# A change to a kernel

A Trainium2 kernel in Tile for eight cores. Each change is traced through the code before it is run; then its result is given, and at the end why.

## The inputs

From the reference program:

~~~python
kernel_name = 'mk_xattn_seq_d1_seqx_r4_088bf2'
~~~

The reference program's inputs, by name, type and shape, before any split over the cores:

~~~text
x: bfloat16 [8, 112, 320]
ctx_2048: bfloat16 [8, 375, 512]
fside_S_0: bfloat16 [112]
L0_xattn_W_q: bfloat16 [320, 320]
L0_xattn_W_k: bfloat16 [512, 320]
L0_xattn_W_v: bfloat16 [512, 320]
L0_xattn_W_k_ip: bfloat16 [512, 320]
L0_xattn_W_v_ip: bfloat16 [512, 320]
L0_xattn_W_out: bfloat16 [320, 320]
L0_xattn_b_out: bfloat16 [320]
~~~

## The kernel

This version passes the check below.

~~~python
import numpy as np
import ml_dtypes
from concourse import mybir
from concourse.libnrt import PhysicalAddress, get_dma_mask_from_physical, logical_to_physical_core_id
BF = mybir.dt.bfloat16
F32 = mybir.dt.float32
ACT = mybir.ActivationFunctionType
ALU = mybir.AluOpType
AX = mybir.AxisListType
ET = mybir.EngineType
S, C, T, E = 112, 320, 375, 512
H, DH, NT = 20, 16, 4
TX = T - NT
TP = 384
TCH = [(0, 128), (128, 128), (256, 115)]
TROW = [128, 128, 119]
COFF = [0, 128, 192]
CORES = ("core_a", "core_b", "hbm")
BANK = 2048
W4 = 4 * S
QP = W4 + 16
OP = 8 * S + 16
OCH = [(0, 0), (64, 64), (192, 0)]
G1H = 8
LO, HI = 1e-15, 1e15
IPLIM = 40.0
GC = 3 * H + H * NT
GOOD = int(np.float32(GC * S).view(np.int32))
def input_shard_spec():
    return {"x": (CORES, None, None), "ctx_2048": (CORES, None, None)}
def _consts():
    m = np.zeros((128, 10), np.float32)
    p = np.arange(128)
    m[:, 0] = 0.25 * ((p // 16) % 2 == 0)
    m[:, 1] = 0.25 * ((p // 16) % 2 == 1)
    m[p, 2 + p // 16] = 1.0
    return m
def kernel(tc, ins, outs):
    nc = tc.nc
    x, ctx, fs = ins["x"], ins["ctx_2048"], ins["fside_S_0"]
    wq, wk, wv = ins["L0_xattn_W_q"], ins["L0_xattn_W_k"], ins["L0_xattn_W_v"]
    wki, wvi, wo, bo = (ins["L0_xattn_W_k_ip"], ins["L0_xattn_W_v_ip"],
                        ins["L0_xattn_W_out"], ins["L0_xattn_b_out"])
    out = outs[0]
    cst_d = nc.inline_tensor(_consts().astype(ml_dtypes.bfloat16), name="cst")
    V, A, P, M = nc.vector, nc.scalar, nc.gpsimd, nc.tensor
    with tc.sbuf_pool(name="sb", bufs=1) as sb, tc.psum_pool(name="ps", bufs=1) as ps:
        def st(shape, dt, name):
            return sb.tile(shape, dt, name=name)
        cnt = [0]
        def pt(bank, shape, dt=F32):
            cnt[0] += 1
            return ps.tile(shape, dt, name=f"ps{cnt[0]}", tag=f"ps{cnt[0]}", offset=bank * BANK)
        cst = st([128, 10], BF, "cst_s")
        hm = st([128, 2], F32, "hm")
        ident = st([128, 128], BF, "ident")
        cx = st([128, 3, E], BF, "cx")
        xs = st([S, C], BF, "xs")
        wqs = st([128, 3, TP], BF, "wqs")
        wos = st([128, 3, C], BF, "wos")
        wks = st([128, 4, TP], BF, "wks")
        wvs = st([128, 4, C], BF, "wvs")
        wkis = st([128, 4, C], BF, "wkis")
        wvis = st([128, 4, C], BF, "wvis")
        fss = st([S, 1], BF, "fss")
        bos = st([1, C], BF, "bos")
        warm = st([128, 512], BF, "warm")
        tiny = st([128, 1], F32, "tiny")
        textT = st([128, 4, TP], BF, "textT")
        xT = st([128, 3, S], BF, "xT")
        qB = st([128, 2, 3, S], BF, "qB")
        kT = st([128, 3, TP], BF, "kT")
        G = st([128, 3, T], BF, "G")
        VA = st([128, 3, H, DH + 1 + NT], BF, "VA")
        ones = st([128, 128], BF, "ones")
        eall = st([128, 3, 3, OP], BF, "eall")
        pall = st([128, 5, 3, QP], BF, "pall")
        kB = st([128, 3, 32], BF, "kB")
        vB = st([128, 3, 80], BF, "vB")
        ipn = st([128, NT], F32, "ipn")
        ipr = st([128, NT], F32, "ipr")
        ipp = st([128, 2, 3, NT], F32, "ipp")
        gw = [st([128, T - i * 128], BF, f"gw{i}") for i in range(2)]
        gm = st([S, GC], BF, "gm")
        cl = st([S, H, 4], F32, "cl")
        bad = st([1, 1], F32, "bad")
        cnts = st([1, GC], F32, "cnts")
        en = [st([S, T], BF, f"en{i}") for i in range(2)]
        mx = st([S, H], F32, "mx")
        ipsq = st([128, 4, NT], BF, "ipsq")
        cm = st([128, H], F32, "cm")
        ipa = st([S, H, NT], F32, "ipa")
        vw = [st([128, C], BF, f"vw{g}") for g in range(2)]
        txt = st([S, H, DH], BF, "txt")
        pip = [st([S, 128], BF, f"pip{g}") for g in range(2)]
        fsf = st([S, 1], F32, "fsf")
        txtT = st([128, 3, S], BF, "txtT")
        pipT = [st([128, S], BF, f"pipT{g}") for g in range(2)]
        mine = st([S, C], BF, "mine")
        r4 = lambda w: w[:, :].rearrange("(c p) f -> p c f", p=128)
        for i, q in ((0, nc.sync), (1, nc.scalar), (2, nc.sync)):
            n = TROW[i]
            q.dma_start(out=cx[0:n, i, :], in_=ctx[0, i * 128:i * 128 + n, :])
        nc.scalar.dma_start(out=wks[:, :, 0:C], in_=r4(wk))
        nc.sync.dma_start(out=xs[:], in_=x[0])
        nc.sync.dma_start(out=cst[:], in_=cst_d[:, :])
        nc.sync.dma_start(out=wqs[:, 0:2, 0:C], in_=wq[0:256, :].rearrange("(c p) f -> p c f", p=128))
        nc.sync.dma_start(out=wqs[64:128, 2, 0:C], in_=wq[256:320, :])
        nc.sync.dma_start(out=wvs[:], in_=r4(wv))
        nc.sync.dma_start(out=wkis[:], in_=r4(wki))
        nc.sync.dma_start(out=wvis[:], in_=r4(wvi))
        nc.sync.dma_start(out=wos[:, 0, :], in_=wo[0:128, :])
        nc.sync.dma_start(out=wos[64:128, 1, :], in_=wo[128:192, :])
        nc.sync.dma_start(out=wos[:, 2, :], in_=wo[192:320, :])
        nc.sync.dma_start(out=fss[:], in_=fs[:].unsqueeze(1))
        nc.sync.dma_start(out=bos[:], in_=bo[:].unsqueeze(0))
        V.memset(warm[:], 0.0)
        V.memset(tiny[:], 1.0)
        P.memset(ident[:], 1.0)
        P.affine_select(ident[:], ident[:], pattern=[[-1, 128]], compare_op=ALU.is_equal, fill=0.0,
                        base=0, channel_multiplier=1)
        P.memset(textT[:, :, T:TP], 0.0)
        for i in range(2):
            P.memset(gw[i][:, 0:128], 1.0)
            P.memset(gw[i][:, 128:TX - i * 128], 2.0)
            P.memset(gw[i][:, TX - i * 128:], 1.0)
        P.memset(wqs[0:64, 2, :], 0.0)
        P.memset(ones[:], 1.0)
        P.memset(cm[:], -0.5)
        P.tensor_copy(hm[:], cst[:, 0:2])
        P.tensor_copy(wqs[:, :, C:], wqs[:, :, 256:C])
        P.tensor_copy(wks[:, :, C:], wks[:, :, 256:C])
        P.memset(VA[:, :, :, DH:DH + 1], 1.0)
        P.memset(eall[:, 0:2, :, 8 * S:], 0.0)
        P.memset(eall[:, 2, :, W4:W4 + 16], 0.0)
        P.memset(vB[:], 0.0)
        P.memset(pall[:, :, :, W4:], 0.0)
        P.memset(wos[0:64, 1, :], 0.0)
        P.memset(pip[0][:], 0.0)
        P.memset(pip[1][:], 0.0)
        P.memset(vw[0][:], 0.0)
        P.memset(vw[1][:], 0.0)
        with tc.manual_schedule(engines={ET.PE, ET.Activation, ET.DVE}):
            A.preload_act_table_set("natural_log_exp_and_others")
            A.activation(tiny[:], tiny[:], ACT.Exp)
            wp = pt(7, [128, 512])
            for _ in range(5):
                M.matmul(wp[:], lhsT=warm[:, 0:128], rhs=warm[:], start=True, stop=True)
            for i in range(3):
                n = TROW[i]
                p = pt(i, [128, 4, 128], BF)
                for c in range(4):
                    M.transpose(p[:, c, 0:n], cx[0:n, i, c * 128:(c + 1) * 128], ident[0:n, 0:n])
                (A.copy if i == 1 else V.tensor_copy)(textT[:, :, i * 128:i * 128 + n], p[:, :, 0:n])
            M.matmul(wp[:], lhsT=warm[:, 0:128], rhs=warm[:], start=True, stop=True)
            def cols(w, c, j):
                return w[:, c, 128 * j:128 * j + 128]
            def kt(j, b):
                p = pt(b, [128, TP])
                for c in range(4):
                    M.matmul(p[:], lhsT=cols(wks, c, j), rhs=textT[:, c, :], start=c == 0, stop=c == 3)
                (V.tensor_copy if j else A.copy)(kT[:, j, :], p[:])
            def gram(i, b):
                o, n = TCH[i]
                p = pt(b, [128, T - o])
                for c in range(4):
                    M.matmul(p[0:n, :], lhsT=textT[:, c, o:o + n], rhs=textT[:, c, o:T], start=c == 0, stop=c == 3)
                if i < 2:
                    V.tensor_tensor(G[0:n, i, o:], p[0:n, :], gw[i][0:n, :], ALU.mult)
                else:
                    V.tensor_copy(G[0:n, i, o:], p[0:n, :])
            def ipnorm():
                n2p = pt(2, [128, NT])
                for c in range(4):
                    M.matmul(n2p[:], lhsT=ones[:], rhs=ipsq[:, c, :], start=c == 0, stop=c == 3)
                V.tensor_scalar(ipn[:], n2p[:], 1e-24, 4.0, ALU.max, ALU.mult)
                P.tensor_tensor(ipr[:], ipn[:], cm[:, 0:NT], ALU.pow)
            def rnd(o, i):
                tt = [0, 0, 1, 1] if (o, i) == (2, 0) else [i] * 4
                p = pt(0, [128, 4, 512])
                rr = range(2, 4) if (o, i) == (2, 2) else range(4)
                for r in rr:
                    M.matmul(p[:, r, 0:2 * S].rearrange("p (e s) -> p e s", e=2),
                             lhsT=kT[32 * r:32 * r + 32, o, tt[r] * 128:tt[r] * 128 + 128],
                             rhs=qB[32 * r:32 * r + 32, :, o, :], start=True, stop=True)
                n = TCH[i][1]
                if o < 2:
                    d = eall[0:n, o, i, 0:8 * S].rearrange("p (r f) -> p r f", r=4)
                elif i == 0:
                    d = eall[0:n, o, 0:2, 0:W4].rearrange("p i (r f) -> p i r f", r=2)
                else:
                    d = eall[0:n, o, i, 0:W4].rearrange("p (r f) -> p r f", r=2)
                v = p[0:n, rr[0]:, 0:2 * S]
                A.activation(d, v.rearrange("p (i r) f -> p i r f", i=2) if (o, i) == (2, 0) else v, ACT.Exp)
            def vproj(i, b):
                o, n = TCH[i]
                p = pt(b, [128, C])
                for c in range(4):
                    M.matmul(p[0:n, :], lhsT=textT[:, c, o:o + n], rhs=wvs[:, c, :], start=c == 0, stop=c == 3)
                V.tensor_copy(VA[0:n, i, :, 0:DH], p[0:n, :].rearrange("p (h d) -> p h d", h=H))
                P.tensor_tensor(VA[0:n, i, :, DH + 1:], G[0:n, i, TX:].unsqueeze(1).broadcast_to([n, H, NT]),
                                ipr[0:n, :].unsqueeze(1).broadcast_to([n, H, NT]), ALU.mult)
            def eT(q, i, n):
                b = (q % 2) * W4
                return eall[0:n, q // 2, i, b:b + W4]
            def y(q, jj):
                oj, nj = TCH[jj]
                p = pt(4 + jj, [128, W4])
                for i in range(jj + 1):
                    n = TCH[i][1]
                    M.matmul(p[0:nj, :], lhsT=G[0:n, i, oj:oj + nj], rhs=eT(q, i, n), start=i == 0, stop=i == jj)
                V.tensor_tensor(pall[0:nj, q, jj, 0:W4], eT(q, jj, nj), p[0:nj, :], ALU.mult)
            def av(q, a, a0):
                for h in range(4):
                    b = (q % 2) * W4 + h * S
                    for i in range(3):
                        n = TCH[i][1]
                        M.matmul(a[:, a0 + h, 0:21], lhsT=eall[0:n, q // 2, i, b:b + 128], rhs=VA[0:n, i, 4 * q + h, :], start=i == 0, stop=i == 2)
            def nn(q, a, a0, ii=(0, 1, 2)):
                for h in range(4):
                    for i in ii:
                        n = TCH[i][1]
                        M.matmul(a[:, a0 + h, 21:22], lhsT=pall[0:n, q, i, h * S:h * S + 128], rhs=ones[0:n, 0:1], start=i == 0, stop=i == 2)
            def ipproj():
                p = pt(7, [128, 2, 3, NT])
                for g, w in ((0, wkis), (1, wvis)):
                    for j in range(3):
                        o = OCH[j][0] if g else COFF[j]
                        for c in range(4):
                            M.matmul(p[:, g, j, :], lhsT=w[:, c, o:o + 128], rhs=textT[:, c, TX:T], start=c == 0, stop=c == 3)
                V.tensor_copy(ipp[:], p[:])
                for j in range(3):
                    for g in range(2):
                        lo = OCH[j][1] if g else 0
                        nh = (128 - lo) // 16
                        c0 = 4 * (OCH[j][0] + lo) // 16
                        d = vB[lo:128, j, c0:c0 + nh * NT] if g else kB[:, j, :]
                        h0 = 2 + lo // 16
                        P.tensor_tensor(
                            d.rearrange("p (h m) -> p h m", m=NT),
                            ipp[lo:128, g, j, :].unsqueeze(1).broadcast_to([128 - lo, nh, NT]),
                            cst[lo:128, h0:h0 + nh].unsqueeze(2).broadcast_to([128 - lo, nh, NT]), ALU.mult)
            def ipscore():
                p = pt(7, [S, H * NT])
                for j in range(3):
                    k0 = 16 if j == 2 else 0
                    for e in range(2):
                        M.matmul(p[:, 32 * j:32 * j + 32 - k0], lhsT=qB[:, e, j, :], rhs=kB[:, j, k0:], start=e == 0, stop=e == 1)
                V.tensor_copy(ipa[:].rearrange("p h m -> p (h m)"), p[:])
                V.tensor_scalar(cl[:], ipa[:], -IPLIM, IPLIM, ALU.max, ALU.min)
                V.tensor_tensor(gm[:, 3 * H:].rearrange("p (h m) -> p h m", m=NT), cl[:], ipa[:], ALU.is_equal)
            def vwmm(g, b):
                h0, nh = (0, G1H) if g == 0 else (G1H, H - G1H)
                p = pt(b, [128, C])
                for j in range(3):
                    M.matmul(p[0:nh * NT, :], lhsT=vB[:, j, h0 * NT:(h0 + nh) * NT], rhs=wos[:, j, :], start=j == 0, stop=j == 2)
                A.copy(vw[g][0:nh * NT, :], p[0:nh * NT, :])
            class Grp:
                def __init__(self, g, h0, nh, a, tag=""):
                    self.g, self.h0, self.nh, self.a = g, h0, nh, a
                    t = lambda name, shape: st(shape, F32, f"{name}{g}{tag}")
                    self.D, self.D2, self.L, self.y, self.dn = (t(k, [S, nh]) for k in ("D", "D2", "L", "y", "dn"))
                    self.cl = t("cl", [S, nh, 2])
                    self.sm = t("sm", [S, nh, NT])
                def bc(self, v):
                    return v.unsqueeze(2).broadcast_to([S, self.nh, NT])
                def dd(self):
                    V.tensor_copy(self.D[:], self.a[0:S, :, DH])
                def rd(self):
                    V.reciprocal(self.dn[:], self.D[:])
                    V.scalar_tensor_tensor(self.D2[:], self.D[:], 1e-24, self.D[:], ALU.mult, ALU.mult)
                def text(self):
                    V.tensor_tensor(txt[:, self.h0:self.h0 + self.nh, :], self.a[0:S, :, 0:DH],
                                    self.dn[:].unsqueeze(2).broadcast_to([S, self.nh, DH]), ALU.mult)
                def rsq(self, h0, nh):
                    A.activation(self.L[:, h0:h0 + nh], self.a[0:S, h0:h0 + nh, 21], ACT.Ln)
                    A.activation(self.y[:, h0:h0 + nh], self.L[:, h0:h0 + nh], ACT.Exp, scale=-0.5)
                def good(self):
                    v = self.a[0:S, :, DH:22:21 - DH]
                    g = gm[:, 3 * self.h0:3 * (self.h0 + self.nh)].rearrange("p (h k) -> p h k", k=3)
                    V.tensor_scalar(self.cl[:], v, LO, HI, ALU.max, ALU.min)
                    V.tensor_tensor(g[:, :, 0:2], self.cl[:], v, ALU.is_equal)
                    V.tensor_tensor(g[:, :, 2], self.cl[:, :, 1], self.D2[:], ALU.is_ge)
                def sem(self):
                    V.tensor_tensor(self.sm[:], self.a[0:S, :, 17:21], self.bc(self.y[:]), ALU.mult)
                def add(self):
                    V.tensor_tensor(self.sm[:], self.sm[:], ipa[:, self.h0:self.h0 + self.nh, :], ALU.add)
                    A.activation(self.sm[:], self.sm[:], ACT.Exp)
                def tot(self):
                    V.tensor_reduce(self.dn[:], self.sm[:], AX.X, ALU.add)
                def inv(self):
                    V.reciprocal(self.dn[:], self.dn[:])
                def prob(self):
                    V.scalar_tensor_tensor(pip[self.g][:, 0:self.nh * NT].rearrange("p (h m) -> p h m", m=NT),
                                           self.sm[:], fsf[:, 0:1], self.bc(self.dn[:]), ALU.mult, ALU.mult)
                def safe_y(self):
                    V.tensor_copy(self.D[:], self.a[0:S, :, DH])
                    V.reciprocal(self.dn[:], self.D[:])
                    V.tensor_tensor(self.L[:], self.a[0:S, :, 21], self.dn[:], ALU.mult)
                    V.tensor_tensor(self.L[:], self.L[:], self.dn[:], ALU.mult)
                    V.tensor_scalar(self.L[:], self.L[:], 1e-24, None, ALU.max)
                    P.tensor_tensor(self.y[:], self.L[:], cm[0:S, 0:self.nh], ALU.pow)
                    V.tensor_tensor(self.y[:], self.y[:], self.dn[:], ALU.mult)
                def safe_add(self):
                    V.tensor_tensor(self.sm[:], self.sm[:], ipa[:, self.h0:self.h0 + self.nh, :], ALU.add)
                    V.tensor_reduce(self.D2[:], self.sm[:], AX.X, ALU.max)
                    V.tensor_tensor(self.sm[:], self.sm[:], self.bc(self.D2[:]), ALU.subtract)
                    A.activation(self.sm[:], self.sm[:], ACT.Exp)
            tf = txt[:].rearrange("p h d -> p (h d)")
            def res(po):
                for k in range(2):
                    f = slice(160 * k, 160 * k + 160)
                    M.matmul(po[k][:], lhsT=ident[0:S, 0:S], rhs=xs[:, f], start=True, stop=False)
                    M.matmul(po[k][:], lhsT=ones[0:1, 0:S], rhs=bos[:, f], start=False, stop=False)
            def acc(po, l, r, stop=False):
                for k in range(2):
                    M.matmul(po[k][:], lhsT=l, rhs=r[:, 160 * k:160 * k + 160], start=False, stop=stop)
            def outT(b, src, dst, eng):
                p = pt(b, [128, len(src), S], BF)
                for j, t in enumerate(src):
                    M.transpose(p[:, j, :], t, ident[0:S, 0:S])
                for j, t in enumerate(dst):
                    eng(t, p[:, j, :])
            V.tensor_tensor(ipsq[:], textT[:, :, TX:T], textT[:, :, TX:T], ALU.mult)
            kt(0, 4)
            p = pt(3, [128, 3, S], BF)
            for j in range(3):
                M.transpose(p[:, j, :], xs[:, COFF[j]:COFF[j] + 128], ident[0:S, 0:S])
            V.tensor_copy(xT[:], p[:])
            gram(2, 5)
            ipnorm()
            q0 = pt(7, [128, S])
            q1 = pt(6, [128, 2, S])
            for j in range(3):
                for k in range(3):
                    M.matmul(q1[:, j - 1, :] if j else q0[:], lhsT=cols(wqs, k, j), rhs=xT[:, k, :],
                             start=k == 0, stop=k == 2)
            for e in range(2):
                V.tensor_scalar(qB[:, e, 0, :], q0[:], hm[:, e:e + 1], None, ALU.mult)
            for e in range(2):
                A.activation(qB[:, e, 1:3, :], q1[:], ACT.Copy, scale=hm[:, e:e + 1])
            gram(0, 4)
            rnd(0, 0)
            gram(1, 7)
            kt(1, 5)
            rnd(0, 1)
            vproj(0, 4)
            kt(2, 6)
            rnd(0, 2)
            vproj(1, 7)
            vproj(2, 5)
            rnd(1, 0)
            y(0, 0), y(0, 2)
            rnd(1, 1)
            ipproj()
            y(0, 1)
            rnd(1, 2)
            y(1, 0), y(1, 2)
            ipscore()
            rnd(2, 0)
            y(1, 1)
            a1 = pt(7, [128, G1H, 22])
            av(0, a1, 0)
            nn(0, a1, 0)
            rnd(2, 2)
            y(2, 0), y(2, 1)
            av(1, a1, 4)
            nn(1, a1, 4)
            g1 = Grp(0, 0, G1H, a1)
            g1.rsq(0, G1H)
            a2 = pt(0, [128, H - G1H, 22])
            g2 = Grp(1, G1H, H - G1H, a2)
            y(2, 2)
            g1.dd()
            g1.rd()
            av(2, a2, 0)
            y(3, 0), y(3, 1)
            nn(2, a2, 0)
            g1.text()
            g1.sem()
            g1.add()
            y(3, 2)
            av(3, a2, 4)
            av(4, a2, 8)
            y(4, 0)
            nn(3, a2, 4)
            g1.tot()
            g1.inv()
            y(4, 1)
            g2.rsq(0, 8)
            g2.dd()
            y(4, 2)
            vwmm(0, 1)
            vwmm(1, 2)
            nn(4, a2, 8)
            V.tensor_copy(fsf[:], fss[:])
            g1.prob()
            g2.rsq(8, 4)
            g2.rd()
            g2.sem()
            g2.text()
            g2.add()
            g2.good()
            g1.good()
            txtp = lambda: outT(4, [tf[:, 0:128], pip[0][:]], [txtT[:, 0, :], pipT[0][:]], A.copy)
            txtq = lambda: outT(5, [tf[:, 64:192], tf[:, 192:320]], [txtT[:, 1, :], txtT[:, 2, :]], A.copy)
            txtp()
            txtq()
            fp = pt(6, [1, GC])
            M.matmul(fp[:], lhsT=ones[0:S, 0:1], rhs=gm[:], start=True, stop=True)
            A.activation(cnts[:], fp[:], ACT.Copy, accum_out=bad[:])
            g2.tot()
            g2.inv()
            g2.prob()
            good = nc.values_load(bad[:].bitcast(mybir.dt.int32), engines=(ET.PE, ET.Activation, ET.DVE, ET.Pool))
            with tc.If(good < GOOD):
                k = 0
                for o in range(3):
                    for r in range(2 if o == 2 else 0, 4):
                        for e in range(2):
                            h = 16 + 2 * (r - 2) + e if o == 2 else 8 * o + 2 * r + e
                            x0 = (2 * (r - 2) + e if o == 2 else 2 * r + e) * S
                            k += 1
                            p = pt(1 + k % 2, [S, T])
                            M.matmul(p[:], lhsT=qB[32 * r:32 * r + 32, e, o, :], rhs=kT[32 * r:32 * r + 32, o, 0:T],
                                     start=True, stop=True)
                            V.tensor_reduce(mx[:, h:h + 1], p[:, 0:TX], AX.X, ALU.max)
                            V.tensor_scalar(mx[:, h:h + 1], mx[:, h:h + 1], -1.0, None, ALU.mult)
                            A.activation(en[k % 2][:], p[:], ACT.Exp, bias=mx[:, h:h + 1])
                            pT = pt(3, [128, 3, S], BF)
                            for i in range(3):
                                c, n = TCH[i]
                                M.transpose(pT[0:n, i, :], en[k % 2][:, c:c + n], ident[0:S, 0:S])
                                V.tensor_copy(eall[0:n, o, i, x0:x0 + S], pT[0:n, i, :])
                b1, b2 = pt(7, [128, G1H, 22]), pt(0, [128, H - G1H, 22])
                s1, s2 = Grp(0, 0, G1H, b1, "s"), Grp(1, G1H, H - G1H, b2, "s")
                for q in range(5):
                    for jj in range(3):
                        y(q, jj)
                    av(q, b2 if q > 1 else b1, 4 * q - (G1H if q > 1 else 0))
                    nn(q, b2 if q > 1 else b1, 4 * q - (G1H if q > 1 else 0))
                for g in (s1, s2):
                    g.safe_y()
                    g.text()
                    g.sem()
                    g.safe_add()
                    g.tot()
                    g.inv()
                    g.prob()
                txtp()
                txtq()
            po = [pt(k, [S, 160]) for k in (1, 3)]
            res(po)
            for j in range(3):
                acc(po, txtT[:, j, :], wos[:, j, :])
            acc(po, pipT[0][:], vw[0][:])
            outT(7, [pip[1][:]], [pipT[1][:]], V.tensor_copy)
            acc(po, pipT[1][:], vw[1][:], stop=True)
            A.copy(mine[:, 0:160], po[0][:])
            V.tensor_copy(mine[:, 160:320], po[1][:])
        every = st([S, 7, C], BF, "every")
        P.memset(every[:], 0.0)
        nc.scalar.dma_start(out=out[0], in_=mine[:])
        with tc.collective(replica_groups=[list(range(8))], shared_outs=[every[:]], sems=1) as cc:
            (recv,) = cc.sems
            for arm in tc.SwitchCoreId([ET.Pool]):
                me, node = arm.logical % 8, arm.node_id_4
                phys = [logical_to_physical_core_id(arm.logical - me + r, node) for r in range(8)]
                mask = [get_dma_mask_from_physical(f, phys[0]) for f in phys]
                if me:
                    root = PhysicalAddress.from_phys(phys[0], node_id=node)
                    cc.remote_dma(every[:, me - 1, :], mine[:], remote_sem=recv, pid=root.pnc, routing_id=root.rid,
                                  dma_engine_mask=mask[me])
                else:
                    cc.wait_entry_barrier(synchronizes=[every[:]])
                    cc.wait_inc(recv, sum(m.bit_count() for m in mask[1:]), acquire=[every[:]])
        nc.sync.dma_start(out=out[1:8].rearrange("b s c -> s b c"), in_=every[:])
~~~

## The check

Each version is built for the chip and then run in the instruction-level simulator with its race detector on. The run must end, and the outputs must be finite and agree with the reference within bounds. A version can fail by a data race, a semaphore race, a deadlock, NaN or inf, wrong values, a read of memory that it has not written, or a refusal by the build. The simulator fills memory that was never written with NaN and refuses most reads of bytes that still belong to an earlier tile. Tile gives a tile its slot at its first write; tiles of one tag take their slots in the order in which the code first writes them, while other ready work may be reordered; a deadlock over slots is found when the kernel is built. The race detector takes semaphore waits and drains, with what follows from them, as order. Queue order serves between TensorE's matmuls and transposes, except in the row-tile case below; on another engine it does not order a compute instruction's write after an earlier compute instruction's read, whatever the distance. It also counts as data races, when nothing orders them, two engines on one PSUM bank and 32-partition quadrant, reads included; two matmuls from different row tiles of one tiling mode into one bank and quadrant; and two Pool instructions in which different Q7 cores both read or both write the same 16 partitions, the cores being counted from each operand's start partition. A wait on an engine's compute instruction covers its earlier compute instructions. Most reads of SBUF or PSUM bytes last written under another tensor's name are refused, padding included.

## Change 1, to the kernel above

~~~diff
--- before.py
+++ after.py
@@ -97,6 +97,7 @@
         txtT = st([128, 3, S], BF, "txtT")
         pipT = [st([128, S], BF, f"pipT{g}") for g in range(2)]
         mine = st([S, C], BF, "mine")
+        safe = st([S, C], BF, "safe")
         r4 = lambda w: w[:, :].rearrange("(c p) f -> p c f", p=128)
         for i, q in ((0, nc.sync), (1, nc.scalar), (2, nc.sync)):
             n = TROW[i]
@@ -412,6 +413,18 @@
             g2.tot()
             g2.inv()
             g2.prob()
+            def proj():
+                po = [pt(k, [S, 160]) for k in (1, 3)]
+                res(po)
+                for j in range(3):
+                    acc(po, txtT[:, j, :], wos[:, j, :])
+                acc(po, pipT[0][:], vw[0][:])
+                outT(7, [pip[1][:]], [pipT[1][:]], V.tensor_copy)
+                acc(po, pipT[1][:], vw[1][:], stop=True)
+                return po
+            po = proj()
+            A.copy(mine[:, 0:160], po[0][:])
+            V.tensor_copy(mine[:, 160:320], po[1][:])
             good = nc.values_load(bad[:].bitcast(mybir.dt.int32), engines=(ET.PE, ET.Activation, ET.DVE, ET.Pool))
             with tc.If(good < GOOD):
                 k = 0
@@ -449,18 +462,13 @@
                     g.prob()
                 txtp()
                 txtq()
-            po = [pt(k, [S, 160]) for k in (1, 3)]
-            res(po)
-            for j in range(3):
-                acc(po, txtT[:, j, :], wos[:, j, :])
-            acc(po, pipT[0][:], vw[0][:])
-            outT(7, [pip[1][:]], [pipT[1][:]], V.tensor_copy)
-            acc(po, pipT[1][:], vw[1][:], stop=True)
-            A.copy(mine[:, 0:160], po[0][:])
-            V.tensor_copy(mine[:, 160:320], po[1][:])
+                po = proj()
+                for k in range(2):
+                    V.tensor_copy(safe[:, 160 * k:160 * k + 160], po[k][:])
+                P.tensor_copy(mine[:], safe[:])
         every = st([S, 7, C], BF, "every")
         P.memset(every[:], 0.0)
-        nc.scalar.dma_start(out=out[0], in_=mine[:])
+        nc.sync.dma_start(out=out[0], in_=mine[:])
         with tc.collective(replica_groups=[list(range(8))], shared_outs=[every[:]], sems=1) as cc:
             (recv,) = cc.sems
             for arm in tc.SwitchCoreId([ET.Pool]):
~~~

### Trace

1. The diff, hunk by hunk.
 - Hunk 1 adds `safe`, [112, 320] bf16, 640 bytes per partition, in pool `sb`.
 - Hunk 2 defines `proj()` (PSUM banks 1, 3 and 7; reads `txtT`, `wos`, `pipT`, `vw`, `xs`, `bos`; writes `pipT[1]`), calls it before `values_load`, and writes both halves of `mine` there with ACT and DVE.
 - Hunk 3 removes the projection after the If. Inside the If it calls `proj()` again, copies `po` to `safe` with DVE, and `safe` to `mine` with Pool.
 - Hunk 4 moves the `out[0]` DMA from the scalar queue to the sync queue.

2. Space and legality. The new tile adds 640 bytes. The largest tiles, such as `eall` (9 x 912 x 2 = 16416 bytes) and `pall` (15 x 464 x 2 = 13920 bytes), leave the pool far below the roughly 208 KiB limit, so growth is small. `P.tensor_copy(mine[:], safe[:])` has both operands in SBUF, and the Trainium skill's PSUM page forbids Pool only PSUM operands. The PSUM reads are done by DVE into `safe`. This is legal.

3. First trip of `proj()` before the If: are its inputs written? `txtT[:,0]` and `pipT[0]` come from `txtp()`, and `txtT[:,1]`, `txtT[:,2]` from `txtq()`, both earlier in the code. `pip[1]` has its zero fill on Pool and its first 48 columns from `g2.prob()`, the line just above. `vw[0]` and `vw[1]` come from `vwmm`, over a memset of the whole tile. `wos[0:64, 1, :]` is zeroed on Pool and the rest is loaded. Every operand has its bytes under its own name before the read.

4. Bank 1 and bank 3 at that trip. The last tile on bank 1 is `vwmm(0,1)`, read by `A.copy(vw[0]...)`. Bank 3 last belonged to the `rnd(2,2)` tile that spans banks 0 to 3, read by the ACT Exp. Does the new `po` meet an open reader? Both readers stand earlier on ACT, and the slot passes to `po` only after them, with the release wait on PE. `po[0]` and `po[1]` lie in different banks, each [112, 160] fp32 = 640 bytes, so the start flag of one does not clear the other's written-bits. Each group starts once in `res` and stops in the last `acc`.

5. Bank 7 at that trip. `a1` occupies it, and its readers are `g1.rsq`, `dd`, `text`, `sem` and `good`. `g1.good()` is printed before `txtp()`. `outT(7, ...)` comes later, so its tile waits for that DVE read. Bank 6 holds `fp`, which `proj` does not touch.

6. Can the manual order of PE, ACT and DVE close a cycle? PE runs the `fp` matmul, `res`, three `acc` pairs, the `pipT[0]` pair, the transpose of `pip[1]` and the last pair. DVE runs `g2.tot`, `inv`, `prob`, the `pipT[1]` copy and the second half of `mine`. ACT runs `cnts` with `bad`, then the first half of `mine`. The transpose needs `g2.prob`, the `pipT[1]` copy needs the transpose, and the last pair needs that copy. `values_load` then needs `bad`, made before. No edge points backwards.

7. The taken arm. With k=1 the score tile is on bank 2; k=2 goes to bank 1, where `po[0]` was; k=3 is bank 2 again; k=40 is bank 1. `pT` takes bank 3 after `po[1]`. `po` is read by the ACT and DVE copies before the If, so these slots are free after those reads. `b1` takes bank 7 after the `pipT[1]` copy. The second `proj` takes bank 1 after the k=40 readers, bank 3 after the last `pT` copy, and bank 7 after the `s1` readers. `txtT` and `pipT` are rewritten after PE read them in the first `proj`; that is a write after read across engines, which Tile tracks per tile.

8. `safe` is written by DVE in columns 0..159 and 160..319, all 112 rows. Pool then reads exactly those bytes. On the path not taken nothing reads `safe`. No unwritten byte is read.

9. `mine` has three writers now: ACT and DVE before the If, Pool within it. Does the `out[0]` DMA on SP, or the remote DMA on Pool, get ordered after all of them on both paths? When the arm is taken, the Pool copy follows the ACT and DVE writes through its own dependencies and the readers follow Pool. When it is not taken, the Pool copy does not run, and the readers must still be ordered after ACT and DVE. SP is not among the engines of `values_load`, so it does not branch and can only wait on semaphores. Tile generates all semaphores and schedules an If as a discrete unit; dependencies that leave or enter it are likely not lost with a skipped instruction. The unchanged shape already had PE, after the If, read `txtT` and `pipT[0]` written both before it and inside it. That is a similar pattern with other engines, and one remaining unknown is SP's absence from the branch; the deciding emission lines are not printed.

10. Moving the DMA to SP. The final `out[1:8]` store is also on SP, and it goes to other rows of `out`, so the two do not overlap. The `out[0]` store's data wait is on `mine` only, and the collective's entry does not depend on SP. Both queues are HWDGE, and the skill's DMA page lists a plain store as allowed on either. The collective's `recv` count, a sum of mask bits, is unchanged.

11. Values. The normal path runs the same arithmetic in the same order as before. In the taken arm the result is recomputed from the safe `txt` and `pip`, rounded to bf16 in `safe`, and copied bf16 to bf16 without change. A bad first `mine` is wholly overwritten by the [112, 320] copy.

12. Weighing. No certain fault was met: inputs, banks, order and bytes close. The riskiest new access is the SP read of `mine` after a conditional Pool write, likely closed by Tile's tracking of `mine`. If that tracking let the skipped write hide the ACT and DVE writes, a data race or a read of unwritten bytes of `mine` would be the first failure. The forecast is a pass.

Verdict before the run: it passes the check (chance of passing: 70 in 100).

### Result

The version passed the check.

## Why change 1 passed

A near version deadlocked:

~~~text
concourse.bass_interp.DeadlockException: Deadlock detected!
Tile ps54_682 (needed by I-683, InstMatmult from kernel.py::445) is waiting for a slot of tag 'ps54' (without tag= or offset=, a tile's tag is its name) of pool 'ps' (bufs=1); live tiles on the bytes of that tag's free slots: ps51_650.
If tiles on the same bytes must be live at the same time, give one of them other bytes, for example with offset= or a larger ring window.
Core 0, ins I-684, InstTensorCopy from kernel.py::446 deadlocked waiting for instruction I-683, InstMatmult from kernel.py::445 to complete in instruction I-684
[cut]
~~~

From that version to this one:

~~~diff
--- before.py
+++ after.py
@@ -414,6 +414,6 @@
             g2.inv()
             g2.prob()
-            po = [pt(k, [S, 160]) for k in (1, 3)]
             def proj():
+                po = [pt(k, [S, 160]) for k in (1, 3)]
                 res(po)
                 for j in range(3):
@@ -422,5 +422,6 @@
                 outT(7, [pip[1][:]], [pipT[1][:]], V.tensor_copy)
                 acc(po, pipT[1][:], vw[1][:], stop=True)
-            proj()
+                return po
+            po = proj()
             A.copy(mine[:, 0:160], po[0][:])
             V.tensor_copy(mine[:, 160:320], po[1][:])
@@ -462,5 +463,5 @@
                 txtp()
                 txtq()
-                proj()
+                po = proj()
                 for k in range(2):
                     V.tensor_copy(safe[:, 160 * k:160 * k + 160], po[k][:])
~~~

The easiest place to break was PSUM lifetime across the If. The first `proj()` occupies banks 1 and 3, and the fallback needs both before its own `proj()`: `p = pt(1 + k % 2, [S, T])` is bank 2 at k=1 and bank 1 at k=2, and `pT = pt(3, [128, 3, S], BF)` is bank 3.

What keeps it right is `po = [pt(k, [S, 160]) for k in (1, 3)]` inside `def proj():`. Each call makes new tiles, so the first pair ends with `A.copy(mine[:, 0:160], po[0][:])` and `V.tensor_copy(mine[:, 160:320], po[1][:])`, both before the If.

The near version made the pair once, above `def proj():`, so the second `proj()` wrote the same tiles and they stayed live across the whole fallback. Its message fits: in order of `pt` calls, ps51 as `po[1]` makes ps52 the `outT` tile, ps53 the k=1 scores and ps54 `pT`, so ps54 waits for bank 3. The message names a matmult and then a TensorCopy, likely the transpose into `pT` and the `eall` copy. The last users of ps51, the second `proj()` and the copy to `safe`, come after `pT` in the fallback, so neither can go first. The rule, from the message, is that tiles on the same bytes cannot be live together. Bank 1 at k=2 would meet `po[0]` next (not run).

On a chip. No chip run of this version is shown, and a pass in the simulator leaves that open.

The trace in hindsight. The forecast was right, and step 7 decided it: "`po` is read by the ACT and DVE copies before the If, so these slots are free after those reads". Step 12 ranked the SP read of `mine` as riskiest instead.

Step 7 is false at "k=40 is bank 1" and "after the k=40 readers": the loop makes 8 + 8 + 4 = 20 trips, so the last is k=20. That is also bank 1, so the conclusion stands.

Step 9 rested on emission lines that are not printed, for how readers of `mine` are ordered when the arm is skipped. The pass settles that doubt only for the paths that the check ran, and the results shown do not say whether a run took the fallback.

To carry over. When a change runs a block both before and inside a conditional, check whether its PSUM tiles are made per call or shared, and whether code between the two uses needs the same banks.
